# A change to a kernel

A Trainium2 kernel in raw Bass. Each change is traced through the code before it is run; then its result is given, and at the end why.

## The inputs

The reference program's inputs, by name, type and shape:

~~~text
x: float32 [8, 256, 128]
ctx_1024: float32 [8, 1601, 128]
L0_attn_W_in: float32 [128, 644]
L0_attn_W_out: float32 [256, 128]
L0_attn_dt_bias: float32 [4]
L0_attn_A_log: float32 [4]
L0_attn_D_skip: float32 [4]
L0_attn_norm_weight: float32 [256]
L0_xattn_Wq: float32 [128, 128]
L0_xattn_bq: float32 [128]
L0_xattn_Wk: float32 [128, 8]
L0_xattn_bk: float32 [8]
L0_xattn_Wv: float32 [128, 8]
L0_xattn_bv: float32 [8]
L0_xattn_Wo: float32 [128, 128]
L0_xattn_bo: float32 [128]
L0_ffn_router: float32 [128, 8]
L0_ffn_experts_gate: float32 [8, 128, 64]
L0_ffn_experts_up: float32 [8, 128, 64]
L0_ffn_experts_down: float32 [8, 64, 128]
L0_ffn_shared_gate: float32 [128, 128]
L0_ffn_shared_up: float32 [128, 128]
L0_ffn_shared_down: float32 [128, 128]
~~~

## The kernel

This version passes the check below. Parts that the changes do not touch are left out, as marked.

~~~python
from contextlib import ExitStack
import numpy as np
import concourse.bass as bass
from concourse import mybir
B, L, D = 8, 256, 128
P = 128
CH = L // P
NT = B * CH
NH, HD, NS = 4, 64, 64
DI = NH * HD
PAIRS = 16
XH, DK = 16, 8
S = 1601
KT = -(-S // P)
SP = KT * P
TAIL = S - (KT - 1) * P
NE, ED, SD = 8, 64, 128
HT = (NE * ED + SD) // P
EPS = 1e-5
PARTS = 3
QK = PARTS * PARTS * DK
# ... lines 22 to 26 left out
SPANS = 4
SPAN = -(-S // SPANS)
# ... lines 29 to 34 left out
CST_IDENT, CST_GT, CST_LE, CST_FREQ, CST_RANK, CST_SEL, CST_W = 0, 128, 256, 384, 400, 408, 408 + 4 * 128
# ... lines 36 to 51 left out
class Steps:
    def __init__(self, eng, sem, index=0, per=0, settle=None):
        self.eng, self.sem, self.base, self.per, self.k, self.settle = eng, sem, index * per, per, 0, settle
    def __call__(self, ins):
        self.k += 1
        ins.then_inc(self.sem, 1)
        self.eng.wait_ge(self.sem, self.base + self.k)
        if self.settle:
            self.settle(self.eng)
    def end(self):
# ... lines 62 to 73 stand in the diff
          ("up_made", 2), ("up_used", 2), ("down_made", 0), ("out_made", 0))
TOP_SHIFT = 3
EB = 2
FINAL = 2
POOL_STEPS, MIX_STEPS, SQUARE_STEPS, MAX_STEPS = 8, 5, 1, 4
N_SMALL = 21
LN_STEPS, MID_E, MID_U, MID_DT, MID_CUM, K_STEPS = 5, 2, 3, 11, 15, 4
def layer_norm_sums(step, X, XC, SQ, st):
    ALU, AX = mybir.AluOpType, mybir.AxisListType
    v = step.eng
    step(v.reduce_sum(st[:, 0, :], X, axis=AX.X))
    step(v.tensor_scalar(st[:, 0, :], st[:, 0, :], -1.0 / D, None, ALU.mult))
    step(v.tensor_tensor(XC, X, bc(st[:, 0, :], 2, D), ALU.add))
    step(v.tensor_tensor(SQ, XC, XC, ALU.mult))
    step(v.reduce_sum(st[:, 1, :], SQ, axis=AX.X))
def bc(ap, axis, n):
    v = ap.unsqueeze(axis)
    shape = list(v.shape)
    shape[axis] = n
    return v.to_broadcast(shape)
def build(nc, x, ctx_1024, W_in, W_out, dt_bias, A_log, D_skip, norm_weight, Wq, bq, Wk, bk, Wv, bv, Wo, bo,
# ... lines 95 to 97 left out
    ds = bass.ds
    es = ExitStack()
    with es:
        def sb(name, shape, dt=f32):
            return es.enter_context(nc.sbuf_tensor(name, shape, dt))
        def sem(name):
            return es.enter_context(nc.semaphore(name))
        X = sb("X", [P, NT, D])
        Z = sb("Z", [P, NT, DI])
        XS = sb("XS", [P, NT, DI])
        BCD = sb("BCD", [P, NT, 2 * NS + NH])
        COS = sb("COS", [P, NT, NH, PAIRS])
        SIN = sb("SIN", [P, NT, NH, PAIRS])
        KSall = sb("KSall", [P, B, SP], bf16)
        Vall = sb("Vall", [P, B, KT, 32])
        ONall = sb("ONall", [P, NT, D])
        CST = sb("CST", [P, CST_W])
        identb = sb("identb", [P, P], bf16)
        selb = sb("selb", [PARTS * NE, HT - 1, P], bf16)
        bigb = sb("bigb", [P, NH, P], bf16)
        Win = sb("Win", [P, 2 * DI + 2 * NS + NH])
        Wout = sb("Wout", [P, 2, D])
# ... lines 120 to 122 left out
        WqS = sb("WqS", [P, D])
        bqS = sb("bqS", [P, 1])
        WkvS = sb("WkvS", [P, 32])
        bkvS = sb("bkvS", [P, 1])
        WoS = sb("WoS", [P, D])
        boS = sb("boS", [P, D])
# ... lines 129 to 131 left out
        WD = sb("WD", [P, HT, D])
        ident = CST[:, CST_IDENT:CST_IDENT + P]
# ... lines 134 to 137 left out
        st = sb("st", [P, 4, NT])
# ... lines 139 to 157 left out
        XC = scr([NT, D])
        SQ = scr([NT, D])
        CTX = [scr([KT, D]) for _ in range(2)]
        CTXT = scr([2048])
        xns = scr([CH, D])
        xnT = scr([CH, P])
        KVT = scr([512])
        KF = scr([16, DK])
        KR = scr([16, DK])
        KPt = [scr([16, DK], bf16) for _ in range(PARTS)]
        KST = scr([16, P], bf16)
# ... lines 169 to 210 left out
        assert taken[0] <= 2 * NT * D + B * L + 512 + PARTS * B * L // 2
        X3T = Z[:, 0:8, :].rearrange("p a b -> p (a b)")
        SG = Z[:, 8:12, :].rearrange("p a b -> p (a b)").rearrange("p (a b) -> p a b", b=512)
        Hb = XS[:, 0:10, :].rearrange("p a b -> p (a b)").rearrange("p (a b) -> p a b", b=512)
        T8 = XS[:, 10:16, :].rearrange("p a b -> p (a b)")
        LG, SH, KY, S1, S2_, PB = [T8[:, k * 128:(k + 1) * 128].rearrange("p (n e) -> p n e", e=NE) for k in range(6)]
        CP = T8[:, 768:768 + 256].bitcast(bf16).rearrange("p (n e) -> p n e", e=32)
# ... lines 218 to 220 left out
        CTs = Z[:, 12:16, :].rearrange("p a b -> p (a b)")[0:PARTS * NE, :].bitcast(bf16)
        PS = es.enter_context(nc.psum_tensor("PS", [P, 8, 512], f32))
# ... lines 223 to 248 left out
        def settle(eng):
            eng.sem_inc(S_("settled"), 1)
        q_dram = nc.dram_tensor("q_parts", (XH, PARTS, DK, B * L), bf16, kind="Internal").ap()
# ... lines 252 to 255 left out
        def bank(k):
            return PS[:, k, :]
        def bankb(k):
            return PS[:, k, :].bitcast(bf16)
        with nc.Block() as block:
            x_in, w_in, c_in, w_set = S_("x_in"), S_("w_in"), S_("c_in"), S_("w_set")
            zeroed, consts_cast = S_("zeroed"), S_("consts_cast")
            ctx_in = [S_("ctx_in0"), S_("ctx_in1")]
            ln_vec, ln_act = S_("ln_vec"), S_("ln_act")
            xn_made, xn_turned, xnT_saved = S_("xn_made"), S_("xn_turned"), S_("xnT_saved")
            projected = [S_("projected0"), S_("projected1")]
            z_saved = [S_("z_saved0"), S_("z_saved1")]
            bcd_saved = [S_("bcd_saved0"), S_("bcd_saved1")]
            ctx_turned = [S_(f"ctx_turned{q}") for q in range(4)]
            ctxT_saved = [S_(f"ctxT_saved{q}") for q in range(4)]
            kv_made, kv_saved, kv_turned, v_saved = S_("kv_made"), S_("kv_saved"), S_("kv_turned"), S_("v_saved")
            k_split, k_steps, k_stacked = S_("k_split"), S_("k_steps"), S_("k_stacked")
            ks_turned = [S_("ks_turned0"), S_("ks_turned1")]
# ... lines 274 to 279 stand in the diff
                sp.dma_start(CST[:, :], consts).then_inc(c_in, 16)
                sp.dma_start(Win[:, :], W_in).then_inc(w_in, 16)
                sp.wait_ge(zeroed, 1)
                def load_context(b, half):
                    main = ctx_1024[:, 0:(KT - 1) * P, :].rearrange("b (p j) d -> p b j d", p=P)
                    tail = ctx_1024[:, (KT - 1) * P:S, :].rearrange("b p d -> p b d")
                    sp.dma_start(CTX[half][:, 0:KT - 1, :].unsqueeze(1), main[:, ds(b, 1)]).then_inc(ctx_in[half], 16)
                    sp.dma_start(CTX[half][0:TAIL, KT - 1:KT, :], tail[:, ds(b, 1)]).then_inc(ctx_in[half], 16)
                load_context(0, 0)
                small = [(WkvS[:, 0:DK], Wk), (WkvS[:, DK:2 * DK], Wv)]
                small += [(bkvS[32 * j:32 * j + DK, :], col(bk)) for j in range(4)]
                small += [(bkvS[32 * j + DK:32 * j + 2 * DK, :], col(bv)) for j in range(4)]
# ... lines 292 to 296 left out
                for n, (to, what) in enumerate(small):
                    sp.dma_start(to, what).then_inc(w_set, 16)
                assert len(small) == N_SMALL
                load_context(1, 1)
                with sp.Fori(1, B // 2) as i:
                    for half in range(2):
                        sp.wait_ge(ctx_turned[3], 2 * i + half - 1)
                        load_context(2 * i + half, half)
                for k, (gate, up) in enumerate(((e_gate, e_up),)):
                    for to, what in ((WG, gate), (WU, up)):
                        sp.dma_start(to[:, 0:NE * ED].rearrange("p (e d) -> p e d", e=NE),
                                     what.rearrange("e h d -> h e d")).then_inc(w_set, 16)
                sp.dma_start(WG[:, NE * ED:], s_gate).then_inc(w_set, 16)
                sp.dma_start(WU[:, NE * ED:], s_up).then_inc(w_set, 16)
                sp.dma_start(WD[:, 0:HT - 1, :], e_down.rearrange("(k e) d h -> (e d) k h", e=2)).then_inc(w_set, 16)
                sp.dma_start(WD[:, HT - 1, :], s_down).then_inc(w_set, 16)
                sp.wait_ge(w_set, 16 * (N_SMALL + 6))
            @block.gpsimd
            def _(pool):
                g = Steps(pool, S_("pool_zeroes"))
                g(nc.gpsimd.memset(WkvS[:, :], 0.0))
                g(nc.gpsimd.memset(bkvS[:, :], 0.0))
                g(nc.gpsimd.memset(eps[:, :], EPS))
                for half in range(2):
                    g(nc.gpsimd.memset(CTX[half][64:P, KT - 1, :], 0.0))
                g(nc.gpsimd.memset(CTXT[:, SP:2048], 0.0))
                g(nc.gpsimd.memset(KST[:, :, :], 0.0))
                g(nc.gpsimd.memset(Vall[:, :, :, :], 0.0))
                g(nc.gpsimd.memset(KST[:, :, MROW:MROW + PARTS], 1.0))
                g(nc.gpsimd.memset(Vall[:, :, 0:KT - 1, DK:DK + 1], 1.0))
                g(nc.gpsimd.memset(Vall[0:TAIL, :, KT - 1:KT, DK:DK + 1], 1.0))
                nc.gpsimd.memset(KSall[:, :, S:SP], 0.0).then_inc(zeroed, 1)
                with pool.Fori(0, B) as b:
                    pool.wait_ge(k_split, b + 1)
                    pool.wait_ge(ks_turned[1], PRIME + b)
                    settle(pool)
                    for j in range(PARTS):
                        to = KST[:, :, 0:QK].rearrange("p t (j i d) -> p t j i d", i=PARTS, j=PARTS)[:, :, j, :, :]
                        last = nc.gpsimd.tensor_copy(to, bc(KPt[j], 2, PARTS))
                    last.then_inc(k_stacked, 1)
            @block.scalar
            def _(act):
                act.wait_ge(zeroed, 1)
                act.wait_ge(ln_vec, LN_STEPS)
# ... lines 341 to 367 stand in the diff
                m(nc.scalar.activation(hb[:, 1, :], hb[:, 1, :], ACT.Exp))
                act.wait_ge(mid_vec, MID_U)
                m(nc.scalar.activation(tm[:, 3, :], tm[:, 2, :], ACT.Ln))
                act.wait_ge(mid_vec, MID_CUM)
                m(nc.scalar.activation(EC[:, :, :], CUM[:, 1, :, :], ACT.Exp, scale=-1.0))
                for n, to in enumerate((SIN, COS)):
                    act.wait_ge(trig_arg, n + 1)
                    nc.scalar.activation(to[:, :, :, :], T2, ACT.Sin).then_inc(sin_made, 1)
                nc.scalar.activation(Z[:, :, :], Z[:, :, :], ACT.Silu).then_inc(z_gated, 1)
            @block.vector
            def _(dve):
                dve.wait_ge(c_in, 16)
                nc.vector.tensor_copy(identb[:, :], ident)
                nc.vector.tensor_copy(selb[:, :, :], CST[0:PARTS * NE, CST_SEL:CST_SEL + (HT - 1) * P]
                                      .rearrange("p (k r) -> p k r", k=HT - 1))
                nc.vector.tensor_scalar(bigb[:, :, :], bc(mask_gt, 1, NH), 30000.0, None, ALU.mult).then_inc(consts_cast, 1)
                dve.wait_ge(x_in, 16)
                v = Steps(dve, ln_vec)
# ... lines 386 to 435 stand in the diff
                dve.wait_ge(bcd_saved[0], PRIME + B)
                dve.wait_ge(bcd_saved[1], PRIME + B)
                m(nc.vector.tensor_tensor(raw, BCD[:, :, 2 * NS:], bc(hb[:, 0, :], 1, NT), ALU.add))
                m(nc.vector.scalar_tensor_tensor(tm[:, 0, :], flat, -1.0, flat, ALU.mult, ALU.min))
                assert m.k == MID_E
                dve.wait_ge(mid_act, 2)
                m(nc.vector.tensor_scalar(tm[:, 2, :], tm[:, 1, :], 1.0, None, ALU.add))
                assert m.k == MID_U
                m(nc.vector.tensor_scalar(tm[:, 4, :], tm[:, 2, :], -1.0, None, ALU.add))
                m(nc.vector.tensor_tensor(tm[:, 4, :], tm[:, 1, :], tm[:, 4, :], ALU.subtract))
                m(nc.vector.reciprocal(tm[:, 5, :], tm[:, 2, :]))
                m(nc.vector.tensor_tensor(tm[:, 4, :], tm[:, 4, :], tm[:, 5, :], ALU.mult))
# ... lines 448 to 450 left out
                m(nc.vector.tensor_tensor(DT[:, 1, :, :], raw, bc(hb[:, 1, :], 1, NT), ALU.mult))
# ... lines 452 to 456 left out
                m(nc.vector.tensor_scalar(CV[:, 0, :, 0, :], cum[:, 0, 0], -1.0, None, ALU.mult))
# ... lines 458 to 462 left out
                fr = freq.unsqueeze(1).unsqueeze(1).to_broadcast(shape)
                m(nc.vector.tensor_tensor(ANG, bc(CUM[:, 0, :, :], 3, PAIRS), fr, ALU.mult))
                for n, (turn, shift) in enumerate(((0.0, 0.0), (0.25, np.pi / 2))):
                    if n:
                        dve.wait_ge(sin_made, 1)
                    m(nc.vector.tensor_scalar(TR, ANG, float(0.5 / np.pi), turn, ALU.mult, ALU.add))
                    m(nc.vector.tensor_scalar(TR, TR, ROUND, ROUND, ALU.add, ALU.subtract))
                    m(nc.vector.scalar_tensor_tensor(T2, TR, -TWO_PI_HI, ANG, ALU.mult, ALU.add))
                    m(nc.vector.scalar_tensor_tensor(T2, TR, -TWO_PI_LO, T2, ALU.mult, ALU.add))
                    m(nc.vector.tensor_scalar(T2, T2, float(shift), PI, ALU.add, ALU.min))
                    nc.vector.tensor_scalar(T2, T2, -PI, None, ALU.max).then_inc(trig_arg, 1)
                    dve.wait_ge(trig_arg, n + 1)
                for k in range(2):
                    m(nc.vector.tensor_scalar(Wout[:, k, :], Wout[:, k, :], nw[:, k:k + 1], None, ALU.mult))
            @block.tensor
            def _(pe):
                pe.wait_ge(c_in, 16)
# ... lines 480 to 537 stand in the diff
                    last = nc.tensor.matmul(bank(0)[:, 64 * c:64 * c + 64], mask, rhs, start=True, stop=True)
                last.then_inc(cum_made, 1)
        with nc.Block() as block:
            mixer_zeroed = S_("mixer_zeroed")
            b_turned_in, b_plain, c_ready, dtx_made = S_("b_rotated"), S_("b_plain"), S_("c_ready"), S_("dtx_made")
            pool_steps, mix_steps, square_steps = S_("pool_steps"), S_("mix_steps"), S_("square_steps")
            seg_made = [S_("seg_made0"), S_("seg_made1")]
            btt_made, btt_saved, ctt_made, ctt_saved = S_("btt_made"), S_("btt_saved"), S_("ctt_made"), S_("ctt_saved")
            seg_summed = [S_("seg_summed0"), S_("seg_summed1")]
# ... lines 547 to 553 left out
            def rotate(eng, step, src, to, t1, t2, n, sem=None):
                sh = [P, CH, NH, PAIRS]
                pair = src[:, :, 0:2 * PAIRS].rearrange("p n (i two) -> p n two i", two=2)
                one, two = (pair[:, :, k, :].unsqueeze(2).to_broadcast(sh) for k in range(2))
# ... lines 558 to 561 left out
                step(eng.tensor_tensor(a, cos, one, ALU.mult))
                step(eng.tensor_tensor(c, sin, two, ALU.mult))
                step(eng.tensor_tensor(dst[:, :, :, :, 0], a, c, ALU.add))
                step(eng.tensor_tensor(a, cos, two, ALU.mult))
                step(eng.tensor_tensor(c, sin, one, ALU.mult))
                final = eng.tensor_tensor(dst[:, :, :, :, 1], a, c, ALU.subtract)
# ... lines 568 to 572 left out
            def _(pool):
                g = Steps(pool, S_("mixer_zeroes"))
# ... lines 575 to 578 left out
                def mixer(b, h):
                    p = Steps(pool, pool_steps, b, POOL_STEPS, settle)
                    n = ds(2 * b, CH)
                    Bp, Cp = BCD[:, n, PAIRS * 2:NS], BCD[:, n, NS + PAIRS * 2:2 * NS]
                    pool.wait_ge(state_made, PRIME + b - 1)
                    pool.wait_ge(btt_made, PRIME + b - 1)
                    settle(pool)
                    nc.gpsimd.tensor_copy(BT[h][:, :, :, PAIRS * 2:], bc(Bp, 2, NH)).then_inc(b_plain, 1)
                    pool.wait_ge(ctt_made, PRIME + b - 1)
                    settle(pool)
                    p(nc.gpsimd.tensor_copy(CT[h][:, :, :, PAIRS * 2:], bc(Cp, 2, NH)))
                    rotate(pool, p, BCD[:, n, NS:2 * NS], CT[h], c1, c2, n)
                    xs4 = XS[:, n, :].rearrange("p n (h e) -> p n h e", h=NH)
                    nc.gpsimd.tensor_tensor(CE[h], CT[h][:, 1, :, :], bc(EC[:, ds(2 * b + 1, 1), :].rearrange("p n h -> p (n h)"), 2, NS),
                                            ALU.mult).then_inc(c_ready, 1)
                    pool.wait_ge(y_made, PRIME + b - 1)
                    settle(pool)
                    p(nc.gpsimd.tensor_tensor(dtx[h], xs4, bc(DT[:, 0, n, :], 3, HD), ALU.mult))
                    nc.gpsimd.tensor_tensor(dtxe[h], dtx[h][:, 0], bc(EC[:, ds(2 * b, 1), :].rearrange("p n h -> p (n h)"), 2, HD),
                                            ALU.mult).then_inc(dtx_made, 1)
                    p.end()
# ... lines 600 to 603 left out
            def _(act):
                def save_btt(b, h):
                    act.wait_ge(btt_made, PRIME + b + 1)
                    act.wait_ge(products_made[1], PRIME + b - 1)
                    nc.scalar.copy(BTT[h], bank(B_TURN).rearrange("p (a t) -> p a t", t=P)).then_inc(btt_saved, 1)
                def save_ctt(b, h):
# ... lines 610 to 614 left out
                    nc.scalar.copy(z[64:P, :, :, 1, :], v[64:P]).then_inc(ctt_saved, 1)
# ... lines 616 to 637 left out
                def save_yt(b):
                    act.wait_ge(yt_made, PRIME + b + 1)
                    act.wait_ge(mix_out, PRIME + b)
                    nc.scalar.copy(YT, bank(B_TURN).rearrange("p (a t) -> p a t", t=P)).then_inc(yt_saved, 1)
# ... lines 642 to 644 left out
                def body(b, h, last=False):
                    save_state(b)
                    if not last:
                        ahead(b + 1, 1 - h)
                        for c in range(CH):
                            make_decays(b + 1, 1 - h, c)
                    square_y(b)
                    save_yt(b)
# ... lines 653 to 662 left out
            def _(dve):
# ... lines 664 to 672 left out
                def make_seg(b, c):
# ... lines 674 to 676 left out
                    nc.vector.tensor_tensor(SR[c], bc(mask_le, 1, NH), bc(adt, 2, P), ALU.mult).then_inc(seg_made[c], 1)
# ... lines 678 to 682 left out
                def gate_y(b):
# ... lines 684 to 694 left out
                    nc.vector.tensor_tensor(Y, Y, Z[:, n, :], ALU.mult).then_inc(y_gated, 1)
                def keep_raw(b):
# ... lines 697 to 701 left out
                    nc.vector.tensor_copy(XC[:, n, :], bank(C_TURN)[:, 0:L].rearrange("p (c d) -> p c d", c=CH)).then_inc(raw_saved, 1)
                def body(b, h, last=False):
                    if not last:
                        rotate_b(b + 1, 1 - h)
                    for c in range(CH):
                        mix(b, h, c)
                    if not last:
                        for c in range(CH):
                            make_seg(b + 1, c)
                    gate_y(b)
                    keep_raw(b)
# ... lines 713 to 722 left out
            def _(pe):
# ... lines 724 to 795 left out
                def body(b, h, last=False):
                    for c in range(CH):
                        products(b, h, c)
                    state(b, h)
                    if not last:
                        turn_b(b + 1, 1 - h)
                        turn_c(b + 1, 1 - h)
                    outputs(b, h)
                    if not last:
                        for c in range(CH):
                            sum_seg(b + 1, c)
                    turn_y(b, last)
                    project_y(b, last)
# ... lines 809 to 819 left out
        with nc.Block() as block:
# ... lines 821 to 840 left out
            def _(act):
# ... lines 842 to 848 left out
                for r in blocks:
                    act.wait_ge(normed_turned, r + 1)
                    nc.scalar.copy(xqT[:, r * TB:(r + 1) * TB], bank(r)).then_inc(normed_saved, 1)
            @block.vector
            def _(dve):
# ... lines 854 to 859 left out
                for r in blocks:
                    n = slice(4 * r, 4 * r + 4)
                    nc.vector.tensor_tensor(XC[:, n, :], XC[:, n, :], bc(st[:, 3, n], 2, D), ALU.mult).then_inc(normed, 1)
                m = Steps(dve, q_steps)
                for r in blocks:
# ... lines 865 to 870 left out
                    nc.vector.tensor_tensor(QP[:, 2, tok], QF, QP[:, 1, tok], ALU.subtract).then_inc(q_parts_made, 1)
# ... lines 872 to 882 left out
        with nc.Block() as block:
            q_stacked = [[S_(f"q_stacked{2 * par + g}") for g in range(2)] for par in range(2)]
            keys_max, keys_exp, values_ready = S_("keys_max"), S_("keys_exp"), S_("values_ready")
            unit_made = [S_(f"unit_made{k}") for k in range(SPANS)]
            unit_taken = [S_(f"unit_taken{k}") for k in range(SPANS)]
            max_steps, max_split, max_turned, max_saved, max_stacked = (
# ... lines 889 to 906 left out
            def _(sp):
                def stack_queries(b, g, par, b_before=None):
                    if b_before is not None:
                        sp.wait_ge(scored[1], PRIME + score_fill(b_before, g, KT, 1))
                    src = q_dram[g * GH:(g + 1) * GH, :, :, ds(L * b, L)].rearrange("h i d t -> (i d) h t")
                    for j in range(PARTS):
                        r = j * PARTS * DK
                        sp.dma_start(Qg[par][g][r:r + PARTS * DK, :].rearrange("p (h t) -> p h t", h=GH), src)\
                            .then_inc(q_stacked[par][g], 16)
# ... lines 916 to 919 left out
                def body(b, par, last=False, queries=True):
                    stack_maxima(b, 1, par)
                    if queries:
                        stack_queries(b + 2, 0, par, b)
                    if not last:
                        stack_maxima(b + 1, 0, 1 - par)
                    if queries:
                        stack_queries(b + 2, 1, par, b)
# ... lines 928 to 938 left out
            def _(act):
                def save_maxima(b, g):
                    act.wait_ge(max_turned, PRIME + 2 * b + g + 1)
                    act.wait_ge(max_stacked, PRIME + 16 * (2 * b + g))
                    nc.scalar.copy(MT[0:PARTS * NQ, :], bankb(AUX)[0:PARTS * NQ, 0:P]).then_inc(max_saved, 1)
# ... lines 944 to 949 left out
                def body(b, last=False):
                    for g in range(2):
                        for kt in range(KT):
                            exponentials(b, g, kt)
                            if kt == KT - FINAL and not (last and g):
                                save_maxima(*following(b, g))
# ... lines 956 to 960 left out
            def _(dve):
                def take_max(b, g, u):
                    qt, k = u // SPANS, u % SPANS
                    dve.wait_ge(unit_made[k], PRIME + (2 * b + g) * NQ + qt + 1)
                    nc.vector.tensor_reduce(NMX[:, k, qt:qt + 1], bank(UNIT + k)[:, 0:SPAN], axis=AX.X, op=ALU.max, negate=True)\
                        .then_inc(unit_taken[k], 1)
                def split_maxima(b, g):
                    m = Steps(dve, max_steps, 2 * b + g, MAX_STEPS)
                    for k in range(SPANS):
                        dve.wait_ge(unit_taken[k], PRIME + (2 * b + g + 1) * NQ)
                    dve.wait_ge(max_turned, PRIME + 2 * b + g)
# ... lines 972 to 976 left out
                    nc.vector.tensor_tensor(MP[:, 2, :], NR, MP[:, 1, :], ALU.subtract).then_inc(max_split, 1)
                    dve.wait_ge(max_split, PRIME + 2 * b + g + 1)
                def save_sums(b, g):
                    dve.wait_ge(summed[parity(g, KT - 1)], PRIME + sum_count(b, g, KT - 1) + 1)
# ... lines 981 to 993 left out
                def body(b, first=False, last=False):
                    for g in range(2):
                        for kt in range(KT):
                            todo = () if last and g else units(kt)
                            for k, u in enumerate(todo):
                                take_max(*following(b, g), u)
                                if k == 1 and kt == 0 and (g or not first):
                                    save_sums(*((b, 0) if g else (b - 1, 1)))
                            if last and g and kt == 0:
                                save_sums(b, 0)
                            if kt == 1 and (g or not first):
                                finish(*((b, 0) if g else (b - 1, 1)))
                        if not (last and g):
                            split_maxima(*following(b, g))
# ... lines 1008 to 1017 left out
            def _(pool):
                def keys_for_max(b):
                    for k in range(SPANS):
                        pool.wait_ge(unit_taken[k], PRIME + 2 * b * NQ)
                    settle(pool)
                    nc.gpsimd.tensor_copy(KSa[0:MROW, :], KSall[0:MROW, ds(b, 1), :].rearrange("p b s -> p (b s)"))\
                        .then_inc(keys_max, 1)
                def keys_for_exp(b, par):
                    pool.wait_ge(scored[1], PRIME + score_fill(b - 1, 0, 0, 0))
                    settle(pool)
                    nc.gpsimd.tensor_copy(KSb[par], KSall[:, ds(b, 1), :].rearrange("p b s -> p (b s)")).then_inc(keys_exp, 1)
                def values(b, par):
                    for r in range(2):
                        pool.wait_ge(summed[r], PRIME + KT * (b - 1))
                    settle(pool)
                    nc.gpsimd.tensor_copy(Vc[par], Vall[:, ds(b, 1), :, :].rearrange("p b k e -> p (b k) e")).then_inc(values_ready, 1)
# ... lines 1034 to 1037 left out
                nc.gpsimd.tensor_copy(KSb[0], KSall[:, 0, :]).then_inc(keys_exp, 1)
                nc.gpsimd.tensor_copy(Vc[0], Vall[:, 0, :, :]).then_inc(values_ready, 1)
# ... lines 1040 to 1044 left out
            def _(pe):
                def fill_unit(b, g, par, turn, u):
                    qt, k = u // SPANS, u % SPANS
                    pe.wait_ge(unit_taken[k], PRIME + (2 * b + g) * NQ + qt)
                    if u == 0:
                        pe.wait_ge(q_stacked[par][g], PRIME + 16 * PARTS * (turn + 1))
                        if g == 0:
                            pe.wait_ge(keys_max, PRIME + b)
                    at = min(k * SPAN, S - SPAN)
                    nc.tensor.matmul(bank(UNIT + k)[:, 0:SPAN], Qg[par][g][:, qt * P:(qt + 1) * P], KSa[:, at:at + SPAN],
                                     start=True, stop=True).then_inc(unit_made[k], 1)
                def turn_maxima(b, g):
                    pe.wait_ge(heads_out, PRIME + 2 * b + g - 1)
                    pe.wait_ge(max_split, PRIME + 2 * b + g + 1)
                    settle(pe)
                    nc.tensor.transpose(bankb(AUX)[0:PARTS * NQ, 0:P], MP.rearrange("p i q -> p (i q)"), identb[:, :])\
                        .then_inc(max_turned, 1)
                def score(b, g, par, kt, j):
                    pe.wait_ge(powered[j % 2], PRIME + score_fill(b, g, kt, j))
                    if kt == 0 and j == 0:
                        pe.wait_ge(max_stacked, PRIME + 16 * (2 * b + g + 1))
                        if g == 0:
                            pe.wait_ge(keys_exp, PRIME + b + 1)
                    nc.tensor.matmul(bank(RING + j % 2), KSb[par][:, kt * P:(kt + 1) * P], Qg[par][g][:, j * 512:(j + 1) * 512],
                                     start=True, stop=True).then_inc(scored[j % 2], 1)
                def weigh(b, g, par, kt):
                    for r in range(2):
                        pe.wait_ge(powered[r], PRIME + score_fill(b, g, kt, 2) + 1)
                    if kt == 0:
                        pe.wait_ge(sums_saved, PRIME + 2 * b + g)
                        if g == 0:
                            pe.wait_ge(values_ready, PRIME + b + 1)
# ... lines 1077 to 1086 left out
                def body(b, par, turn, first=False, last=False):
                    for g in range(2):
                        more = not (g == 1 and last)
                        after = following(b, g)
                        after_par, after_turn = (par, turn) if g == 0 else (1 - par, turn + par)
                        for kt in range(KT):
                            todo = list(units(kt)) if more else []
                            def maxima(first, n):
                                for u in todo[first:first + n]:
                                    fill_unit(*after, after_par, after_turn, u)
                            maxima(0, 1)
                            score(b, g, par, kt, 0)
                            maxima(1, 2)
                            score(b, g, par, kt, 1)
                            if kt:
                                weigh(b, g, par, kt - 1)
                            elif g:
                                weigh(b, 0, par, KT - 1)
                            elif not first:
                                weigh(b - 1, 1, 1 - par, KT - 1)
                            score(b, g, par, kt, 2)
                            maxima(3, 2)
                            score(b, g, par, kt, 3)
                            maxima(5, len(todo))
                            if kt == 1 and (g or not first):
                                finish(*((b, 0) if g else (b - 1, 1)))
                            if kt == KT - FINAL and more:
                                turn_maxima(*after)
# ... lines 1115 to 1128 left out
        with nc.Block() as block:
# ... lines 1130 to 1143 left out
            def _(sp):
                o = out.rearrange("b (c p) d -> p (b c) d", p=P)
                with sp.Fori(0, NT * P // TB) as q:
                    sp.wait_ge(out_made, PRIME + q + 1)
                    sp.dma_start(o[:, ds(4 * q, 4), :], X[:, ds(4 * q, 4), :]).then_inc(stored, 16)
                sp.wait_ge(stored, 16 * (NT * P // TB))
            @block.scalar
            def _(act):
                for r in blocks:
                    act.wait_ge(on_turned, r + 1)
                    nc.scalar.copy(X3T[:, r * TB:(r + 1) * TB], bank(r)).then_inc(onT_saved, 1)
# ... lines 1155 to 1158 left out
                for r in blocks:
                    act.wait_ge(x3_turned, r + 1)
                    nc.scalar.copy(X3T[:, r * TB:(r + 1) * TB], bank(r)).then_inc(x3_saved, 1)
# ... lines 1162 to 1164 left out
                nc.scalar.copy(CTs[:, :].rearrange("p (k t) -> p k t", k=2),
                               PS[0:PARTS * NE, 4:6, :].bitcast(bf16)).then_inc(coef_saved, 1)
# ... lines 1167 to 1172 left out
            def _(dve):
                nc.vector.tensor_tensor(X[:, :, :], X[:, :, :], bc(boS[:, :], 1, NT), ALU.add).then_inc(bias_added, 1)
# ... lines 1175 to 1184 left out
                for r in blocks:
                    n = slice(4 * r, 4 * r + 4)
                    nc.vector.tensor_tensor(XC[:, n, :], XC[:, n, :], bc(st[:, 3, n], 2, D), ALU.mult).then_inc(xn3_made, 1)
# ... lines 1188 to 1207 left out
                part = [CP[:, :, i * NE:(i + 1) * NE] for i in range(PARTS)]
# ... lines 1209 to 1211 left out
                nc.vector.tensor_tensor(part[2], CR, part[1], ALU.subtract).then_inc(coef_split, 1)
                with dve.Fori(0, NT * P // TB) as q:
                    dve.wait_ge(down_made, PRIME + q)
                    for k in range(HT):
# ... lines 1216 to 1218 left out
                        if k < HT - 1:
# ... lines 1220 to 1222 left out
                            nc.vector.tensor_tensor(Hb[:, k, :], Hb[:, k, :], bank(4 + par), ALU.mult).then_inc(up_used[par], 1)
                        else:
                            nc.vector.tensor_tensor(Hb[:, k, :], SG[:, par, :], bank(2 + par), ALU.mult).then_inc(up_used[par], 1)
# ... lines 1226 to 1298 left out
~~~

## The check

Each version is built for the chip and then run in the instruction-level simulator with its race detector on. The run must end, and the outputs must be finite and agree with the reference within bounds. A version can fail by a data race, a semaphore race, a deadlock, NaN or inf, wrong values, a read of memory that it has not written, or a refusal by the build. The simulator fills memory that was never written with NaN and refuses most reads of bytes that still belong to an earlier tile. The race detector takes semaphore waits and drains, with what follows from them, as order. Queue order serves between TensorE's matmuls and transposes, except in the row-tile case below; on another engine it does not order a compute instruction's write after an earlier compute instruction's read, whatever the distance. It also counts as data races, when nothing orders them, two engines on one PSUM bank and 32-partition quadrant, reads included; two matmuls from different row tiles of one tiling mode into one bank and quadrant; and two Pool instructions in which different Q7 cores both read or both write the same 16 partitions, the cores being counted from each operand's start partition. A wait on an engine's compute instruction covers its earlier compute instructions. Most reads of SBUF or PSUM bytes last written under another tensor's name are refused, padding included.

## Change 1, to the kernel above

~~~diff
--- before.py
+++ after.py
@@ -62,12 +62,13 @@
         assert self.k == self.per, (self.sem, self.k, self.per)
 PRIME = 2
 PRIMED = (("projected", 2), ("z_saved", 2), ("bcd_saved", 2), ("xnT_saved", 0), ("xn_turned", 0), ("ctxT_saved", 4),
-          ("kv_made", 0), ("kv_turned", 0), ("k_stacked", 0), ("ks_turned", 2), ("ks_saved", 2),
+          ("kv_made", 0), ("kv_turned", 0), ("v_saved", 0), ("k_stacked", 0), ("ks_turned", 2), ("ks_saved", 2),
           ("b_rotated", 0), ("b_plain", 0), ("c_ready", 0), ("dtx_made", 0), ("seg_made", 2), ("btt_made", 0),
           ("btt_saved", 0), ("ctt_made", 0), ("ctt_saved", 0), ("seg_summed", 2), ("decays_made", 2),
           ("products_made", 2), ("mixed", 2), ("state_made", 0), ("state_saved", 0), ("y_made", 0), ("y_read", 0),
           ("y_gated", 0), ("yt_made", 0), ("yt_saved", 0), ("mix_out", 0), ("raw_saved", 0), ("squared", 0),
-          ("q_stacked", 4), ("keys_max", 0), ("keys_exp", 0), ("values_ready", 0), ("unit_made", SPANS), ("unit_taken", SPANS), ("max_split", 0), ("max_turned", 0),
+          ("q_stacked", 4), ("keys_max", 0), ("keys_exp", 0), ("values_ready", 0),
+          ("unit_made", SPANS), ("unit_taken", SPANS), ("max_split", 0), ("max_turned", 0),
           ("max_saved", 0), ("max_stacked", 0), ("scored", 2), ("powered", 2), ("summed", 2), ("sums_saved", 0),
           ("sums_turned", 0), ("heads_out", 0),
           ("gate_made", 2), ("gate_used", 2),
@@ -274,6 +275,8 @@
             ks_saved = [S_("ks_saved0"), S_("ks_saved1")]
             mid_vec, mid_act, cum_made = S_("mid_vec"), S_("mid_act"), S_("cum_made")
             trig_arg, sin_made, z_gated = S_("trig_arg"), S_("sin_made"), S_("z_gated")
+            XN, ZX, STACK, CTXB, KV = 0, (1, 2), 4, (5, 6), 7
+            BC = [bank(3)[:, 0:2 * NS + NH], bank(XN)[:, CH * P:CH * P + 2 * NS + NH]]
             @block.sync
             def _(sp):
                 sp.dma_start(X[:, :, :], x.rearrange("b (c p) d -> p (b c) d", p=P)).then_inc(x_in, 16)
@@ -341,27 +344,31 @@
                 a = Steps(act, ln_act)
                 a(nc.scalar.activation(st[:, 2, :], st[:, 1, :], ACT.Ln, bias=eps[:, :], scale=1.0 / D))
                 a(nc.scalar.activation(st[:, 3, :], st[:, 2, :], ACT.Exp, scale=-0.5))
-                with act.Fori(0, B // 2) as i:
-                    for half in range(2):
-                        b = 2 * i + half
-                        act.wait_ge(xn_turned, PRIME + b + 1)
-                        act.wait_ge(projected[1], PRIME + b)
-                        nc.scalar.copy(xnT[:, :, :], bank(0)[:, 0:CH * P].rearrange("p (c t) -> p c t", c=CH))\
-                            .then_inc(xnT_saved, 1)
-                        for c in range(CH):
-                            act.wait_ge(projected[c], PRIME + b + 1)
-                            settle(act)
-                            n = ds(2 * b + c, 1)
-                            nc.scalar.copy(Z[:, n, :], bank(1 + 2 * c)[:, 0:DI].unsqueeze(1))
-                            nc.scalar.copy(XS[:, n, :], bank(1 + 2 * c)[:, DI:2 * DI].unsqueeze(1)).then_inc(z_saved[c], 1)
-                        if half == 0:
-                            act.wait_ge(w_set, 16 * N_SMALL)
-                        act.wait_ge(kv_made, PRIME + b + 1)
-                        act.wait_ge(kv_turned, PRIME + b)
-                        nc.scalar.activation(KVT[:, :], bank(7), ACT.Identity, bias=bkvS[:, :]).then_inc(kv_saved, 1)
-                        act.wait_ge(ks_turned[0], PRIME + b + 1)
+                def keep_stack(b):
+                    act.wait_ge(ks_turned[0], PRIME + b + 1)
+                    settle(act)
+                    nc.scalar.copy(KSall[:, ds(b, 1), 0:8 * P], bankb(STACK).unsqueeze(1)).then_inc(ks_saved[0], 1)
+                def body(b, first=False):
+                    act.wait_ge(xn_turned, PRIME + b + 1)
+                    act.wait_ge(projected[1], PRIME + b)
+                    nc.scalar.copy(xnT[:, :, :], bank(XN)[:, 0:CH * P].rearrange("p (c t) -> p c t", c=CH)).then_inc(xnT_saved, 1)
+                    for c in range(CH):
+                        act.wait_ge(projected[c], PRIME + b + 1)
                         settle(act)
-                        nc.scalar.copy(KSall[:, ds(b, 1), 0:8 * P], bankb(7).unsqueeze(1)).then_inc(ks_saved[0], 1)
+                        n = ds(2 * b + c, 1)
+                        nc.scalar.copy(Z[:, n, :], bank(ZX[c])[:, 0:DI].unsqueeze(1))
+                        nc.scalar.copy(XS[:, n, :], bank(ZX[c])[:, DI:2 * DI].unsqueeze(1)).then_inc(z_saved[c], 1)
+                    if first:
+                        act.wait_ge(w_set, 16 * N_SMALL)
+                    else:
+                        keep_stack(b - 1)
+                    act.wait_ge(kv_made, PRIME + b + 1)
+                    act.wait_ge(kv_turned, PRIME + b)
+                    nc.scalar.activation(KVT[:, :], bank(KV), ACT.Identity, bias=bkvS[:, :]).then_inc(kv_saved, 1)
+                body(0, first=True)
+                with act.Fori(1, B) as b:
+                    body(b)
+                keep_stack(B - 1)
                 m = Steps(act, mid_act)
                 act.wait_ge(mid_vec, MID_E)
                 m(nc.scalar.activation(tm[:, 1, :], tm[:, 0, :], ACT.Exp))
@@ -386,50 +393,60 @@
                 layer_norm_sums(v, X[:, :, :], XC, SQ, st)
                 assert v.k == LN_STEPS
                 dve.wait_ge(ln_act, 2)
-                with dve.Fori(0, B // 2) as i:
-                    for half in range(2):
-                        b = 2 * i + half
-                        dve.wait_ge(xn_turned, PRIME + b)
-                        n = ds(2 * b, CH)
-                        nc.vector.tensor_tensor(xns[:, :, :], XC[:, n, :], bc(st[:, 3, n], 2, D), ALU.mult).then_inc(xn_made, 1)
-                        def keep_ctxT(q, n):
-                            dve.wait_ge(ctx_turned[q], b + 1)
-                            dve.wait_ge(kv_made, PRIME + b)
-                            nc.vector.tensor_copy(CTXT[:, 512 * q:512 * q + n], bank(5 + q % 2)[:, 0:n]).then_inc(ctxT_saved[q], 1)
-                        def keep_bcd(c):
-                            dve.wait_ge(projected[c], PRIME + b + 1)
-                            settle(dve)
-                            nc.vector.tensor_copy(BCD[:, ds(2 * b + c, 1), :], bank(2 + 2 * c)[:, 0:2 * NS + NH].unsqueeze(1))\
-                                .then_inc(bcd_saved[c], 1)
-                        keep_ctxT(0, 512)
-                        keep_ctxT(1, 512)
-                        keep_bcd(0)
-                        keep_ctxT(2, 512)
-                        keep_ctxT(3, P)
-                        keep_bcd(1)
-                        k = Steps(dve, k_steps, b, K_STEPS)
-                        dve.wait_ge(kv_turned, PRIME + b + 1)
-                        if half == 0:
-                            dve.wait_ge(zeroed, 1)
-                        kv = bank(7).rearrange("p (s j e) -> p j s e", s=4, j=4)
-                        settle(dve)
-                        k(nc.vector.tensor_copy(KF.rearrange("p (j s) d -> p j s d", j=4), kv[:, :, :, 0:DK]))
-                        settle(dve)
-                        for j in range(3):
-                            nc.vector.tensor_copy(Vall[:, ds(b, 1), 4 * j:4 * j + 4, 0:DK], kv[:, j:j + 1, :, DK:2 * DK])
-                        nc.vector.tensor_copy(Vall[0:TAIL, ds(b, 1), KT - 1:KT, 0:DK], kv[0:TAIL, 3:4, 0:1, DK:2 * DK])\
-                            .then_inc(v_saved, 1)
-                        dve.wait_ge(k_stacked, PRIME + b)
-                        k(nc.vector.tensor_copy(KPt[0], KF))
-                        k(nc.vector.tensor_tensor(KR, KF, KPt[0], ALU.subtract))
-                        k(nc.vector.tensor_copy(KPt[1], KR))
-                        k.end()
-                        nc.vector.tensor_tensor(KPt[2], KR, KPt[1], ALU.subtract).then_inc(k_split, 1)
-                        dve.wait_ge(k_split, b + 1)
-                        dve.wait_ge(ks_turned[1], PRIME + b + 1)
-                        settle(dve)
-                        nc.vector.tensor_copy(KSall[:, ds(b, 1), 8 * P:S], bankb(7)[:, 0:S - 8 * P].unsqueeze(1))\
-                            .then_inc(ks_saved[1], 1)
+                def make_xn(b):
+                    dve.wait_ge(xn_turned, PRIME + b)
+                    n = ds(2 * b, CH)
+                    nc.vector.tensor_tensor(xns[:, :, :], XC[:, n, :], bc(st[:, 3, n], 2, D), ALU.mult).then_inc(xn_made, 1)
+                def keep_ctxT(b, q, n):
+                    dve.wait_ge(ctx_turned[q], b + 1)
+                    dve.wait_ge(kv_made, PRIME + b)
+                    nc.vector.tensor_copy(CTXT[:, 512 * q:512 * q + n], bank(CTXB[q % 2])[:, 0:n]).then_inc(ctxT_saved[q], 1)
+                def keep_bcd(b, c):
+                    dve.wait_ge(projected[c], PRIME + b + 1)
+                    settle(dve)
+                    nc.vector.tensor_copy(BCD[:, ds(2 * b + c, 1), :], BC[c].unsqueeze(1))\
+                        .then_inc(bcd_saved[c], 1)
+                def keep_stack(b):
+                    dve.wait_ge(ks_turned[1], PRIME + b + 1)
+                    settle(dve)
+                    nc.vector.tensor_copy(KSall[:, ds(b, 1), 8 * P:S], bankb(STACK)[:, 0:S - 8 * P].unsqueeze(1))\
+                        .then_inc(ks_saved[1], 1)
+                def body(b, first=False, last=False):
+                    keep_ctxT(b, 0, 512)
+                    keep_ctxT(b, 1, 512)
+                    keep_bcd(b, 0)
+                    keep_ctxT(b, 2, 512)
+                    keep_ctxT(b, 3, P)
+                    keep_bcd(b, 1)
+                    if not first:
+                        keep_stack(b - 1)
+                    if not last:
+                        make_xn(b + 1)
+                    k = Steps(dve, k_steps, b, K_STEPS)
+                    dve.wait_ge(kv_turned, PRIME + b + 1)
+                    if first:
+                        dve.wait_ge(zeroed, 1)
+                    kv = bank(KV).rearrange("p (s j e) -> p j s e", s=4, j=4)
+                    settle(dve)
+                    k(nc.vector.tensor_copy(KF.rearrange("p (j s) d -> p j s d", j=4), kv[:, :, :, 0:DK]))
+                    settle(dve)
+                    for j in range(3):
+                        nc.vector.tensor_copy(Vall[:, ds(b, 1), 4 * j:4 * j + 4, 0:DK], kv[:, j:j + 1, :, DK:2 * DK])
+                    nc.vector.tensor_copy(Vall[0:TAIL, ds(b, 1), KT - 1:KT, 0:DK], kv[0:TAIL, 3:4, 0:1, DK:2 * DK])\
+                        .then_inc(v_saved, 1)
+                    dve.wait_ge(k_stacked, PRIME + b)
+                    k(nc.vector.tensor_copy(KPt[0], KF))
+                    k(nc.vector.tensor_tensor(KR, KF, KPt[0], ALU.subtract))
+                    k(nc.vector.tensor_copy(KPt[1], KR))
+                    k.end()
+                    nc.vector.tensor_tensor(KPt[2], KR, KPt[1], ALU.subtract).then_inc(k_split, 1)
+                    dve.wait_ge(k_split, b + 1)
+                make_xn(0)
+                body(0, first=True)
+                with dve.Fori(1, B - 1) as b:
+                    body(b)
+                body(B - 1, last=True)
+                keep_stack(B - 1)
                 m = Steps(dve, mid_vec)
                 raw = DT[:, 0, :, :]
                 flat = raw.rearrange("p n h -> p (n h)")
@@ -480,58 +497,68 @@
                 pe.wait_ge(w_in, 16)
                 pe.wait_ge(consts_cast, 1)
                 pe.wait_ge(zeroed, 1)
-                with pe.Fori(0, B // 2) as i:
-                    for half in range(2):
-                        b = 2 * i + half
-                        def turn_ctx(q, n):
-                            if q < 2:
-                                pe.wait_ge(ctxT_saved[q + 2], PRIME + b)
-                            else:
-                                pe.wait_ge(ctxT_saved[q - 2], PRIME + b + 1)
-                            for t in range(n):
-                                last = nc.tensor.transpose(bank(5 + q % 2)[:, t * P:(t + 1) * P], CTX[half][:, 4 * q + t, :], ident)
-                            last.then_inc(ctx_turned[q], 1)
-                        def project(c):
-                            pe.wait_ge(xnT_saved, PRIME + b + 1)
-                            pe.wait_ge(z_saved[c], PRIME + b)
-                            pe.wait_ge(bcd_saved[c], PRIME + b)
-                            nc.tensor.matmul(bank(1 + 2 * c), xnT[:, c, :], Win[:, 0:2 * DI], start=True, stop=True)
-                            nc.tensor.matmul(bank(2 + 2 * c)[:, 0:2 * NS + NH], xnT[:, c, :], Win[:, 2 * DI:],
-                                             start=True, stop=True).then_inc(projected[c], 1)
-                        pe.wait_ge(xn_made, b + 1)
-                        pe.wait_ge(xnT_saved, PRIME + b)
-                        for c in range(CH):
-                            last = nc.tensor.transpose(bank(0)[:, c * P:(c + 1) * P], xns[:, c, :], ident)
-                        last.then_inc(xn_turned, 1)
-                        pe.wait_ge(ctx_in[half], 32 * (i + 1))
-                        turn_ctx(0, 4)
-                        turn_ctx(1, 4)
-                        project(0)
-                        turn_ctx(2, 4)
-                        turn_ctx(3, 1)
-                        project(1)
-                        if half == 0:
-                            pe.wait_ge(w_set, 16 * N_SMALL)
-                        for q in range(4):
-                            pe.wait_ge(ctxT_saved[q], PRIME + b + 1)
+                def turn_ctx(b, half, q, n):
+                    if q < 2:
+                        pe.wait_ge(ctxT_saved[q + 2], PRIME + b)
+                    else:
+                        pe.wait_ge(ctxT_saved[q - 2], PRIME + b + 1)
+                    for t in range(n):
+                        last = nc.tensor.transpose(bank(CTXB[q % 2])[:, t * P:(t + 1) * P], CTX[half][:, 4 * q + t, :], ident)
+                    last.then_inc(ctx_turned[q], 1)
+                def project(b, c):
+                    pe.wait_ge(xnT_saved, PRIME + b + 1)
+                    pe.wait_ge(z_saved[c], PRIME + b)
+                    pe.wait_ge(bcd_saved[c], PRIME + b)
+                    nc.tensor.matmul(bank(ZX[c]), xnT[:, c, :], Win[:, 0:2 * DI], start=True, stop=True)
+                    nc.tensor.matmul(BC[c], xnT[:, c, :], Win[:, 2 * DI:], start=True, stop=True)\
+                        .then_inc(projected[c], 1)
+                def turn_stack(b, part):
+                    if part == 0:
+                        pe.wait_ge(k_stacked, PRIME + b + 1)
                         pe.wait_ge(ks_saved[1], PRIME + b)
-                        for j in range(4):
-                            last = nc.tensor.matmul(PS[32 * j:32 * j + 32, 7, :], WkvS[:, :], CTXT[:, 512 * j:512 * j + 512],
-                                                    start=True, stop=True)
-                        last.then_inc(kv_made, 1)
-                        pe.wait_ge(kv_saved, b + 1)
-                        for t in range(4):
-                            last = nc.tensor.transpose(bank(7)[:, t * P:(t + 1) * P], KVT[:, t * P:(t + 1) * P], ident)
-                        last.then_inc(kv_turned, 1)
-                        pe.wait_ge(k_stacked, PRIME + b + 1)
-                        pe.wait_ge(v_saved, b + 1)
-                        for t in range(8):
-                            last = nc.tensor.transpose(bankb(7)[:, t * P:(t + 1) * P], KST[:, t, :], identb[:, :])
-                        last.then_inc(ks_turned[0], 1)
+                    else:
                         pe.wait_ge(ks_saved[0], PRIME + b + 1)
-                        for t in range(8, KT):
-                            last = nc.tensor.transpose(bankb(7)[:, (t - 8) * P:(t - 7) * P], KST[:, t, :], identb[:, :])
-                        last.then_inc(ks_turned[1], 1)
+                    for t in (range(8), range(8, KT))[part]:
+                        last = nc.tensor.transpose(bankb(STACK)[:, (t % 8) * P:(t % 8 + 1) * P], KST[:, t, :], identb[:, :])
+                    last.then_inc(ks_turned[part], 1)
+                def body(b, half, turn, first=False):
+                    pe.wait_ge(xn_made, b + 1)
+                    pe.wait_ge(xnT_saved, PRIME + b)
+                    pe.wait_ge(bcd_saved[1], PRIME + b)
+                    for c in range(CH):
+                        last = nc.tensor.transpose(bank(XN)[:, c * P:(c + 1) * P], xns[:, c, :], ident)
+                    last.then_inc(xn_turned, 1)
+                    pe.wait_ge(ctx_in[half], 32 * (turn + 1))
+                    turn_ctx(b, half, 0, 4)
+                    turn_ctx(b, half, 1, 4)
+                    project(b, 0)
+                    turn_ctx(b, half, 2, 4)
+                    turn_ctx(b, half, 3, 1)
+                    project(b, 1)
+                    if not first:
+                        turn_stack(b - 1, 0)
+                    if first:
+                        pe.wait_ge(w_set, 16 * N_SMALL)
+                    for q in range(4):
+                        pe.wait_ge(ctxT_saved[q], PRIME + b + 1)
+                    pe.wait_ge(v_saved, PRIME + b)
+                    for j in range(4):
+                        last = nc.tensor.matmul(PS[32 * j:32 * j + 32, KV, :], WkvS[:, :], CTXT[:, 512 * j:512 * j + 512],
+                                                start=True, stop=True)
+                    last.then_inc(kv_made, 1)
+                    if not first:
+                        turn_stack(b - 1, 1)
+                    pe.wait_ge(kv_saved, b + 1)
+                    for t in range(4):
+                        last = nc.tensor.transpose(bank(KV)[:, t * P:(t + 1) * P], KVT[:, t * P:(t + 1) * P], ident)
+                    last.then_inc(kv_turned, 1)
+                body(0, 0, 0, first=True)
+                with pe.Fori(0, B // 2 - 1) as i:
+                    for k in range(2):
+                        body(2 * i + 1 + k, 1 - k, i + k)
+                body(B - 1, 1, B // 2 - 1)
+                for part in range(2):
+                    turn_stack(B - 1, part)
                 pe.wait_ge(mid_vec, MID_DT)
                 for c, mask in enumerate((mask_gt, mask_le)):
                     rhs = DT[:, :, :, :].rearrange("p k (b c) h -> p k b c h", c=2)[:, :, :, c, :]
~~~

### Trace

1. Hunks in order.
 - PRIMED: `("v_saved", 0)` is added; the `unit_made` line is only split.
 - Block head: banks XN=0, ZX=(1,2), STACK=4, CTXB=(5,6), KV=7; `BC` is bank 3 columns 0..131 and bank 0 columns 256..387.
 - Scalar: a peeled body 0, a loop over 1..7, `keep_stack(b - 1)` inside, `keep_stack(7)` after.
 - Vector: `make_xn` one batch ahead; `keep_stack` one batch late; body 0 and body 7 peeled.
 - Tensor: `turn_stack(b-1, part)` one batch late on bank 4; a pair loop over b=1..6; a new wait `bcd_saved[1]`; the wait on `v_saved` moves before the KV matmuls.

2. Width of BC. 2*NS+NH = 132; CH*P = 256; 256+132 = 388, under 512 fp32. Each matmul output stays in one bank, and `BCD[:, ds(2*b+c,1), :]` is 132 wide. The shapes agree. `project` writes Win[:, 0:512] to bank 1 or 2, one whole bank.

3. Bank 0 now has two tenants: can they collide, or can a `start=True` harm the other? PE transposes xn(b) after `bcd_saved[1] >= PRIME + b`, so b copies of BC[1] are done. Scalar reads it after `xn_turned >= PRIME+b+1`. `project(b,1)` writes columns 256..387 only after `xnT_saved >= PRIME+b+1`. Vector reads after `projected[1]`, and xn(b+1) waits for that read. So PE, Scalar, PE, Vector, PE form a chain. The Trainium skill's PSUM page states that `first_mm` clears bits of the whole bank and not data; nothing accumulates across these writes, so the cleared bits alter no value.

4. Banks 1, 2, 3. `project(b,c)` waits for `z_saved[c] >= PRIME+b` and `bcd_saved[c] >= PRIME+b`. The z increment sits on the XS copy, the second of two Scalar reads, and covers the Z copy before it. These are one bank per reader, where bank 3 is read by Vector alone. Nothing is unordered there.

5. Banks 5, 6. `turn_ctx` keeps both waits: for q<2, `ctxT_saved[q+2] >= PRIME+b`; for q>=2, `ctxT_saved[q-2] >= PRIME+b+1`. At b=0 the first is met by the priming of 2. CTXT is rewritten only after `kv_made >= PRIME+b`, that is after the matmuls of b-1 read it.

6. Bank 7: can the KV matmuls of b overwrite what Vector still reads of b-1? The old `ks_saved[1]` guard is gone from this spot, as the stacks live in bank 4. The new guard is `v_saved >= PRIME+b`. At b=0 that is 2, met by priming; at b=1 it is 3, met by Vector's last Vall copy of batch 0. The KF copy and three Vall copies precede that copy on the same engine, and the KF copy was waited for by `k(...)`. Scalar's read of b-1 is ordered by PE's own `kv_saved >= b`. PE then overwrites with transposes after `kv_saved >= b+1`, and Vector reads after `kv_turned`. Closed. The name `v_saved` is incremented only by Vector in the printed lines, and no printed wait still expects the unprimed count.

7. Bank 4. `turn_stack(b,0)` waits for `k_stacked >= PRIME+b+1` and `ks_saved[1] >= PRIME+b`, so Vector's read of b-1 has ended. Part 1 waits for `ks_saved[0] >= PRIME+b+1`, Scalar's read. Vector reads after `ks_turned[1]`. Part 0 fills 8*128 = 1024 bf16, the whole bank; part 1 writes t=8..12 at (t % 8), 640 columns, of which 577 are read. These are full words in even runs, and outputs are bf16 transposes as before.

8. Does the one-batch delay break KST or KPt? Pool writes KST(b) after `k_split >= b+1` and `ks_turned[1] >= PRIME+b`, which means the b-1 stack is turned. Vector rewrites KPt after `k_stacked >= PRIME+b`. KR is rewritten after `k_split` was waited for. KF is rewritten after K steps that read it were waited for. Steps: four `k(...)` calls equal K_STEPS=4, with base 4*b.

9. Is there a cyclic wait? Trip b=1.
 - PE: xn(1) needs `xn_made >= 2`; `make_xn(1)` is in Vector body 0 before its wait on `kv_turned`, and needs `xn_turned >= 3`, from PE body 0. But before it Vector body 0 does only ctxT and bcd copies, all fed by PE body 0.
 - PE then does `turn_stack(0,0)`: needs `k_stacked >= 3`, from Pool after `k_split >= 1`, the end of Vector body 0. Scalar's `keep_stack(0)` follows and precedes its KV activation.
 - PE KV matmuls need ctxT copies of b=1, which Vector does before `keep_stack(0)`. PE `turn_stack(0,1)` then needs `ks_saved[0] >= 3`, which Scalar gives without waiting for `kv_made`.
 - Vector `keep_stack(0)` gets `ks_turned[1] >= 3`, then goes to `make_xn(2)` and `kv_turned >= 4`. PE gets `kv_saved >= 2` from Scalar. The trip drains.

10. Middle trip b=4: `turn_stack(3,0)` needs `ks_saved[1] >= 5`, three Vector saves, the third in body 3. Available. Last: body 7 has no `make_xn(8)`; after it `turn_stack(7,0)` needs `k_stacked >= 10`, and Pool's b=7 needs `ks_turned[1] >= 9`, seven stacks, the seventh in body 7. Scalar's and Vector's trailing `keep_stack(7)` supply the saves that part 1 needs and consume its result. No wait is left unmet.

11. Peeled context indices. PE calls (0,0,0); then i=0..2 gives (1,1,0),(2,0,1),(3,1,1),(4,0,2),(5,1,2),(6,0,3); then (7,1,3). Needed `ctx_in`: b=6 asks half 0 for 128, four loads of 32; b=7 asks half 1 for 128. Sync refills a half after `ctx_turned[3] >= b-1`, so loads of one half do not overlap in flight before the wait on them.

12. Can the single `w_set` wait be met by other increments? The later weight loads start only after `ctx_turned[3] >= 6`, past PE body 5. PE's wait is in body 0, and Scalar's wait precedes `kv_saved` 1, which PE body 0 needed. So both waits end before those increments. The w_set wait before KV on PE sits after body 0's projections, where Wk and Wv are first needed. `zeroed` on Vector precedes its first Vall write.

13. xns written early: `make_xn(b+1)` waits for `xn_turned >= PRIME+b+1`, so PE has read xns(b). xnT is rewritten after `projected[1] >= PRIME+b`. KSall columns are disjoint between Scalar (0..1023), Vector (1024..1600) and Pool's zeroed tail.

14. End of the block. The `cum` matmuls into bank 0 wait for `mid_vec >= MID_DT`, after Vector's `bcd_saved[1] >= PRIME + B` and its `keep_stack(7)`. Vector's last keep follows `ks_turned[1]`, which follows Scalar's save, so later scratch reuse finds KST, KPt and KVT finished. The scratch layout itself is left out. The purpose of `settle` is likewise left out; every dynamic copy that had it keeps it.

15. Weighing. No fault was met on any trip. The riskiest new access is BC[1] in bank 0 beside the xn transposes, closed by `pe.wait_ge(bcd_saved[1], PRIME + b)` ahead of the transposes and by the `xnT_saved` wait in `project`. Next is the KV bank, closed by `pe.wait_ge(v_saved, PRIME + b)`. The forecast is that the version passes.

Verdict before the run: it passes the check (chance of passing: 92 in 100).

### Result

The version passed the check.

## Why change 1 passed

A near version failed with a data race:

~~~text
PsumBankConflict: PSUM bank conflict (core 0): DVE READ(PS) and the earlier PE WRITE(PS) both use PSUM bank 3, partitions 0-31, and nothing orders them: the earlier instruction is PE instruction #19 and engine DVE is only synchronized with PE instructions through #12.
Prior Instruction I-705 :  PE Matmult out=[dt.float32@PS_set+1536:[[4096, 128], [1, 132]]] in=[dt.float32@Win_set+512:[[644, 128], [1, 132]], dt.float32@SCR_set+9856:[[18200, 128], [1, 128]]] start_tensor_calc=True stop_tensor_calc=True tile_size=(128, 128) tile_position=(0, 0)  update:S[projected1]++1
[cut]
~~~

From that version to this one:

~~~diff
--- before.py
+++ after.py
@@ -276,5 +276,6 @@
             mid_vec, mid_act, cum_made = S_("mid_vec"), S_("mid_act"), S_("cum_made")
             trig_arg, sin_made, z_gated = S_("trig_arg"), S_("sin_made"), S_("z_gated")
-            XN, ZX, BC, STACK, CTXB, KV = 0, (1, 2), (3, 3), 4, (5, 6), 7
+            XN, ZX, STACK, CTXB, KV = 0, (1, 2), 4, (5, 6), 7
+            BC = [bank(3)[:, 0:2 * NS + NH], bank(XN)[:, CH * P:CH * P + 2 * NS + NH]]
             @block.sync
             def _(sp):
@@ -404,5 +405,5 @@
                     dve.wait_ge(projected[c], PRIME + b + 1)
                     settle(dve)
-                    nc.vector.tensor_copy(BCD[:, ds(2 * b + c, 1), :], bank(BC[c])[:, 0:2 * NS + NH].unsqueeze(1))\
+                    nc.vector.tensor_copy(BCD[:, ds(2 * b + c, 1), :], BC[c].unsqueeze(1))\
                         .then_inc(bcd_saved[c], 1)
                 def keep_stack(b):
@@ -510,5 +511,5 @@
                     pe.wait_ge(bcd_saved[c], PRIME + b)
                     nc.tensor.matmul(bank(ZX[c]), xnT[:, c, :], Win[:, 0:2 * DI], start=True, stop=True)
-                    nc.tensor.matmul(bank(BC[c])[:, 0:2 * NS + NH], xnT[:, c, :], Win[:, 2 * DI:], start=True, stop=True)\
+                    nc.tensor.matmul(BC[c], xnT[:, c, :], Win[:, 2 * DI:], start=True, stop=True)\
                         .then_inc(projected[c], 1)
                 def turn_stack(b, part):
@@ -524,4 +525,5 @@
                     pe.wait_ge(xn_made, b + 1)
                     pe.wait_ge(xnT_saved, PRIME + b)
+                    pe.wait_ge(bcd_saved[1], PRIME + b)
                     for c in range(CH):
                         last = nc.tensor.transpose(bank(XN)[:, c * P:(c + 1) * P], xns[:, c, :], ident)
~~~

The risky place is where each chunk's 132-column product lands. `project(b, 1)` waits on `bcd_saved[1]`, never on `bcd_saved[0]`, so on one trip PE may write `BC[1]` before Vector has copied `BC[0]`. This is safe only because the two are in different banks.

The near version had `BC` as `(3, 3)`. Its message names PE instruction #19, updating `projected1` at offset 1536 = 3*512, which is bank 3. On the first trip, 2 xn transposes, 8 context transposes and 2 matmuls make #12, the end of `project(0, 0)`. Five more transposes and two matmuls make #19. Vector, having waited for `projected[0]`, is ordered through #12 only. The reading copy is `keep_bcd(0, 0)`: it is Vector's only read of bank 3 between its waits on `projected[0]` and `projected[1]`.

The decisive line puts `BC[1]` in bank 0, columns 256 to 387. `project` waits for `xnT_saved` before writing there, and `pe.wait_ge(bcd_saved[1], PRIME + b)` holds the next transposes. `xn_made` also covers that last order, since `make_xn(b + 1)` follows `keep_bcd(b, 1)` on Vector.

The deciding rule is the check's, and the Trainium skill's PSUM page also states it: two engines on one bank and quadrant must be ordered. The kernel before the change used `bank(2 + 2 * c)`, so banks 2 and 4 kept the products apart.

On a chip. No chip run of this version is shown, and a pass in the simulator leaves that open.

The trace in hindsight. The forecast was right. Steps 3 and 4 decided it: bank 0's users are chained by `xnT_saved`, `projected[1]` and `bcd_saved[1]`, and bank 3 is written only by `project(b, 0)`, which waits for `bcd_saved[0]`, the copy by Vector, its only reader. The trace did not state that `project(b, 1)` lacks a wait on `bcd_saved[0]`, the hazard that separate banks remove.
Step 12 is false in "past PE body 5": `ctx_turned[3]` reaches 6 inside body 5, at `turn_ctx(b, half, 3, 1)`, before that body's `project(b, 1)`. Its conclusion stands, because both `w_set` waits end by body 0.
Step 14 rested on left-out scratch lines. The pass settles, for the simulator, the delayed stack turns and the trailing `keep_stack(B - 1)`.

To carry over. When PSUM outputs with one saved-semaphore each are moved to new banks, check for every bank that the writer waits on all engines still reading that bank, not only on the semaphore of its own output.
